# A change to a kernel

A Trainium2 kernel in raw Bass. Each change is traced through the code before it is run; then its result is given, and at the end why.

## The inputs

From the reference program:

~~~python
kernel_name = 'mk_vit_tower_cls_d1_tok_img1024_r4_2dd9b1'
~~~

The reference program's inputs, by name, type and shape:

~~~text
x: float32 [16, 3, 256, 256]
cls_tok: float32 [1, 1, 256]
L0_tok_scharr: float32 [2, 1, 3, 3]
L0_attn_W_qkv: float32 [256, 768]
L0_attn_W_out: float32 [256, 256]
L0_ffn_ln1_w: float32 [256]
L0_ffn_ln2_w: float32 [256]
L0_ffn_wqkv: float32 [384, 256]
L0_ffn_wo: float32 [256, 256]
L0_ffn_gate_w: float32 [8, 256]
L0_ffn_w13: float32 [8, 1024, 256]
L0_ffn_w2: float32 [8, 256, 512]
~~~

## The kernel

This version passes the check below. Parts that the changes do not touch are left out, as marked.

~~~python
from contextlib import ExitStack
import numpy as np
import concourse.bass as bass
from concourse import mybir
P = 128
ALU = mybir.AluOpType
ACT = mybir.ActivationFunctionType
AX = mybir.AxisListType
F32 = mybir.dt.float32
F32R = mybir.dt.float32r
BF16 = mybir.dt.bfloat16
I32 = mybir.dt.int32
U32 = mybir.dt.uint32
B, C3, HW = 16, 3, 256
D = 256
NT = HW // P
KT = D // P
NH, HD = 16, 16
NKV = 4
# ... lines 20 to 23 left out
PAIRS = NH // 2
QC = P + 2
SC = QC + 2 * P + 2
KC = 2 * P + 2
TC = 3 * P
# ... lines 29 to 40 left out
def constants():
# ... lines 42 to 52 left out
    ms, mt = [], []
    for a in range(2):
# ... lines 55 to 57 left out
        ms.append(grow(np.concatenate([c0, see(q0, s0), c1, see(q1, s0), see(q1, s1)], 1)))
        mt.append(grow(np.concatenate([see(m, k), see(m + P, k), see(m + P, k + P)], 1)))
    mask_s = np.stack(ms, 1)
    mask_t = np.stack(mt, 1)
# ... lines 62 to 64 left out
    rope = np.stack([np.cos(ang), np.sin(ang)], 1).astype(np.float32)
# ... lines 66 to 75 left out
    return {"c_shift": shifts, "c_ident": ident, "c_masks": mask_s, "c_maskt": mask_t,
            "c_rope": rope, "c_prefix": prefix, "c_small": small}
def vit_tower(nc, x, cls_tok, scharr, wqkv1, wout1, ln1, ln2, wqkv2, wo2, gate, w13, w2,
              c_shift, c_ident, c_masks, c_maskt, c_rope, c_prefix, c_small, out):
    hs = nc.dram_tensor("hs", [DUMP + 2 * P, D], F32, kind="Internal").ap()
    ys = nc.dram_tensor("ys", [MT * P, D], F32, kind="Internal").ap()
    rs = nc.dram_tensor("rs", [B, P, NT * D], F32, kind="Internal").ap()
# ... lines 83 to 87 left out
    def sem(name):
        if name not in sems:
            sems[name] = root.enter_context(nc.semaphore(name))
        return sems[name]
    def sb(ctx, name, shape, dt=F32):
        return ctx.enter_context(nc.sbuf_tensor(name, shape, dt))
    with root:
# ... lines 95 to 100 left out
        cls_res = sb(root, "cls_res", [P, D])
        unit = [root.enter_context(nc.psum_tensor(f"unit{n}", [P, 2, 512], F32)) for n in range(2)]
        bank = [unit[n // 2][:, n % 2] for n in range(4)]
        bank += [root.enter_context(nc.psum_tensor(f"bank{n}", [P, 512], F32))[:] for n in range(4, 8)]
# ... lines 105 to 107 left out
        identb = sb(A, "identb", [P, P], BF16)
        mask_s = sb(A, "mask_s", [P, 2, SC], BF16)
        mask_t = sb(A, "mask_t", [P, 2, TC], BF16)
        rope = sb(A, "rope", [P, 2, NT, 8])
# ... lines 112 to 115 left out
        w_qkv1 = sb(A, "w_qkv1", [P, KT, 3 * D])
        w_out1 = sb(A, "w_out1", [P, KT, D])
        w_qkv2 = sb(A, "w_qkv2", [P, KT, 384])
        w_out2 = sb(A, "w_out2", [P, KT, D])
        w_gate = sb(A, "w_gate", [P, KT, NE])
        vc = [sb(A, f"vc{a}", [P, NH, HD + 1]) for a in range(2)]
        prob = [sb(A, f"prob{n}", [P, 2, TC]) for n in range(2)]
        stage = sb(A, "stage", [P, 1024])
# ... lines 124 to 126 left out
        for s in range(2):
            z = Slot()
            slots.append(z)
            z.s = s
            z.xin = sb(A, f"xin{s}", [P, NT, C3, HW])
            z.gray = sb(A, f"gray{s}", [P, NT, HW + 2])
            z.halo = sb(A, f"halo{s}", [6, NT, HW])
            z.h0 = sb(A, f"h0{s}", [P, NT, D])
            z.tmp = sb(A, f"tmp{s}", [P, NT, D])
            z.y = sb(A, f"y{s}", [P, NT, D])
            z.hn = sb(A, f"hn{s}", [P, NT, D])
            z.yT = sb(A, f"yT{s}", [P, KT, 2 * P])
            z.xn = z.hn
            z.res = sb(A, f"res{s}", [P, NT, D])
            z.qhl = sb(A, f"qhl{s}", [P, 2, 2, 2 * P], F32R)
            z.khl = sb(A, f"khl{s}", [P, 2, 2, 2 * P], F32R)
            z.v = [sb(A, f"v1{s}", [P, NT, NH, HD + 1]), sb(A, f"v2{s}", [P, NT, NKV, HD + 1])]
# ... lines 144 to 146 left out
            z.osum = sb(A, f"osum{s}", [P, NT, NH, HD + 1])
            z.ocls = z.osum
            z.rden = sb(A, f"rden{s}", [P, NT, NH])
            z.mx = sb(A, f"mx{s}", [P, NT, NH])
            z.scls = sb(A, f"scls{s}", [P, NT, NH])
# ... lines 152 to 155 left out
            z.st = sb(A, f"st{s}", [P, NT, 2])
# ... lines 157 to 171 left out
            z.qst = sb(A, f"qst{s}", [66, NH, 2 * P], F32R)
            z.kst = [sb(A, f"kst0{s}", [66, NH, KC], F32R), sb(A, f"kst1{s}", [66, NKV, KC], F32R)]
# ... lines 174 to 176 left out
        w2s = sb(M, "w2s", [P, FT, NE, D])
# ... lines 178 to 187 left out
        zrow = sb(M, "zrow", [P, D])
# ... lines 189 to 193 left out
        xt = [sb(M, f"xt{n}", [P, D]) for n in range(2)]
# ... lines 195 to 197 left out
        guT = [sb(M, f"guT{n}", [P, FT, P]) for n in range(2)]
        yo = [sb(M, f"yo{n}", [P, D]) for n in range(2)]
        fr = [sb(M, f"fr{n}", [P, NT, D]) for n in range(2)]
        fy = [sb(M, f"fy{n}", [P, NT, 2, D]) for n in range(2)]
        fw = [sb(M, f"fw{n}", [P, NT, 2]) for n in range(2)]
        fidx = [sb(M, f"fidx{n}", [P, NT, 2], I32) for n in range(2)]
# ... lines 204 to 231 stand in the diff
                "qkv2": ["qkv2a", "qkv2b"], "qk2": ["tr_q2", "tr_k2"], "mt1": ["mt2"], "tr_o2": ["tr_o2"],
                "out2": ["out2"], "tr_x": ["tr_x"], "lgt": ["lgt"], "rank": ["rank"]}
        class Part:
            def __init__(self, order, uses_before, own_before, turns):
                self.order = order
                self.uses = [(s, g) for _, s, stage in order for g in USES.get(stage, [])]
                self.uses_before, self.own_before = uses_before, own_before
                self.turns, self.place, self.i = turns, {}, 0
        first = Part(FIRST, 0, 0, 1)
        body = Part(BODY, len(first.uses), FIRST_OWN, ITERS - 1)
        last = Part(LAST, body.uses_before + body.turns * len(body.uses),
                    body.own_before + body.turns * BODY_OWN, 1)
        assert len(body.uses) % 2 == 0
        at = [first]
        def go_through(eng, stages):
            def steps(part, i):
                at[0] = part
                for ahead, s, stage in part.order:
                    if stage in stages:
                        stages[stage](i + ahead if ahead else i, s)
            steps(first, -1)
            with eng.Fori(0, ITERS - 1) as i:
                body.i = i
                steps(body, i)
            steps(last, ITERS - 1)
# ... lines 257 to 260 left out
        def gbank(s, g):
            return bank[6 + use_before(s, g) % 2]
        def order_of(i, s, a):
            return i * 4 + 2 * a + s
# ... lines 265 to 271 left out
        def tile(t):
            return slice(t, t + 1) if isinstance(t, int) else bass.ds(t, 1)
        def wait_met(eng, which, value):
            if not (isinstance(value, int) and value <= 0):
                eng.wait_ge(which, value)
        def written(i, s, g):
            return sem("g_written"), turn(len(body.uses)) + use_before(s, g) + 1
        def read_sem(s, g):
            return sem(f"bank{6 + use_before(s, g) % 2}_read")
        def read(i, s, g):
            return read_sem(s, g), turn(len(body.uses) // 2) + use_before(s, g) // 2 + 1
        def g_free(pe, i, s, g):
            wait_met(pe, read_sem(s, g), turn(len(body.uses) // 2) + use_before(s, g) // 2)
        CLS = ["load", "shift_ok", "bn", "aggr", "var", "pow", "ln", "tr", "trc", "qkv", "kh", "kl", "vcopy",
               "kdma", "tro", "troc", "out", "res",
               "bn2", "aggr2", "var2", "pow2", "va2", "vb2", "pow2b", "y2", "hn2", "tr2", "tr2c", "qkv2", "qkv2c",
               "trk", "kh2", "kl2", "vcopy2", "kdma2", "tro2", "troc2", "out2", "x2", "res2",
               "bn3", "aggr3", "sq3", "var3", "pow3", "xn3", "tr3", "tr3c", "lgt", "lgtc",
               "max", "midx", "midf", "dif", "exp", "den", "w0", "w1", "oh0", "oh1", "cnt", "rank0", "pose", "posm",
# ... lines 291 to 293 left out
        def cstep(ins, name, check=[0]):
# ... lines 295 to 297 left out
        def _(sp):
            n_const = 0
            for dst, src in ((small[:], c_small), (ident[:], c_ident), (shift[:], c_shift), (rope[:], c_rope),
                             (w_qkv1[:], wqkv1), (w_out1[:], wout1), (w_qkv2[:], wqkv2), (w_out2[:], wo2),
                             (w_gate[:], gate), (lnw[:, 0], ln1), (lnw[:, 1], ln2),
                             (stage[:, 0:2 * SC], c_masks.rearrange("p a c -> p (a c)")),
# ... lines 304 to 314 left out
            sp.dma_start(stage[:, 0:2 * TC], c_maskt.rearrange("p a c -> p (a c)")).then_inc(sem("stage2"), 16)
            sp.wait_ge(sem("mask_t_cast"), 1)
            sp.dma_start(stage[:, 0:2 * P], c_prefix).then_inc(sem("stage3"), 16)
            for a in range(2):
# ... lines 319 to 323 left out
                for z in slots:
                    for part, row in ((0, 0), (1, 16), (0, 32), (1, 48)):
                        src = kd[a][part].rearrange("m (h d) q -> d (m h) q", d=HD)[:, 0:KV_HEADS[a], 0:2]
                        sp.dma_start(z.kst[a][row:row + 16, :, 0:2].bitcast(F32), src).then_inc(sem("kcls"), 16)
            def load(i, s):
                z = slots[s]
                wait_met(sp, sem("gray"), i * 2 + s - 1)
# ... lines 331 to 333 left out
            def halo(i, s):
                z = slots[s]
                sp.wait_ge(sem("gray"), i * 2 + s + 1)
                for dx in range(3):
                    sp.dma_start(z.halo[dx:dx + 1, 1], z.gray[P - 1:P, 0, dx:dx + HW]).then_inc(sem(f"halo{s}"), 16)
                    sp.dma_start(z.halo[3 + dx:4 + dx, 0], z.gray[0:1, 1, dx:dx + HW]).then_inc(sem(f"halo{s}"), 16)
            def stack(i, s, a):
                z = slots[s]
                sp.wait_ge(*read(i, s, ("q1", "tr_q2")[a]))
                sp.dma_start(qd[s].rearrange("a m p q -> p (a m) q"),
                             z.qhl[:].rearrange("p a m q -> p (a m) q").bitcast(F32)).then_inc(sem(f"qd{s}"), 16)
                sp.wait_ge(*read(i, s, ("k1", "tr_k2")[a]))
# ... lines 346 to 349 left out
                for part, row in ((0, 0), (0, 16), (1, 32), (1, 48)):
                    sp.dma_start(z.qst[row:row + 16].bitcast(F32),
                                 qd[s][part].rearrange("m (h d) q -> d (m h) q", d=HD)).then_inc(sem(f"qst{a}{s}"), 16)
                sp.wait_ge(sem(f"kd{s}"), 16 * (2 * i + a + 1))
                for part, row in ((0, 0), (1, 16), (0, 32), (1, 48)):
                    src = kd[s][part].rearrange("m (h d) q -> d (m h) q", d=HD)[:, 0:KV_HEADS[a]]
                    sp.dma_start(z.kst[a][row:row + 16, :, 2:KC].bitcast(F32), src).then_inc(sem(f"kst{a}{s}"), 16)
            def maxrows(i, s, a):
                z = slots[s]
                sp.wait_ge(*read(i, s, f"mt{a + 1}"))
                sp.dma_start(md[s], z.mT[:]).then_inc(sem(f"md{s}"), 16)
                sp.wait_ge(sem(f"md{s}"), 16 * (2 * i + a + 1))
                sp.dma_start(z.qst[64:66].bitcast(F32), md[s].rearrange("(a h) q -> a h q", a=2))\
# ... lines 363 to 368 left out
            go_through(sp, {"load": load, "gray": halo, "qk1": lambda i, s: stack(i, s, 0),
                            "mt0": lambda i, s: maxrows(i, s, 0), "qk2": lambda i, s: stack(i, s, 1),
                            "mt1": lambda i, s: maxrows(i, s, 1), "xn": residual})
# ... lines 372 to 387 left out
            def move(t, n, load=True):
                if load:
# ... lines 390 to 402 left out
            move(MT - 3, 1, load=False)
            move(MT - 2, 0, load=False)
            move(MT - 1, 1, load=False)
# ... lines 406 to 424 left out
        def _(pool):
            pool_engine.append(pool)
            pool.memset(edgew[:], 0.0).then_inc(sem("edgew_clear"), 1)
            for z in slots:
                pool.memset(z.gray[:], 0.0).then_inc(sem("cleared"), 1)
# ... lines 430 to 432 left out
            steps = 8
            for part in (slots[0].kst[0][64:66], slots[1].kst[0][64:66], slots[0].kst[1][64:66],
                         slots[1].kst[1][64:66], vc[0][:], vc[1][:]):
                pool.wait_ge(sem("cleared"), steps)
                pool.memset(part if part.dtype == F32 else part.bitcast(F32), 1.0).then_inc(sem("cleared"), 1)
                steps += 1
            for n, name in enumerate(("res_saved0", "res_saved1", "fo0", "fo1",
# ... lines 440 to 451 left out
            for k in range(2):
                pool.indirect_dma_start(out=hs, out_offset=bass.IndirectOffsetOnAxis(ap=Z.pos[:, 0, k:k + 1], axis=0),
                                        in_=Z.xn[:, 0], in_offset=None).then_inc(sem(f"scat{k}"), 16)
            def rope_half(i, s):
                z = slots[s]
                pool.wait_ge(*read(i, s, "qkv2b"))
                x1, x2 = z.qkv[:, :, 0:20, 0:8], z.qkv[:, :, 0:20, 8:16]
                co = rope[:, 0].unsqueeze(2).broadcast_to([P, NT, 20, 8])
                si = rope[:, 1].unsqueeze(2).broadcast_to([P, NT, 20, 8])
# ... lines 461 to 466 left out
                pool.tensor_copy(z.v[1][:, :, :, 0:HD], z.qkv[:, :, 20:24, :]).then_inc(sem("v2"), 1)
            def class_value(i, s, a):
                z = slots[s]
                pool.wait_ge(sem("pcls"), order_of(i, s, a) + 1)
# ... lines 471 to 473 left out
            def scatter(i, s):
                z = slots[s]
                wait_apart(pool, sem("pos"), i * 2 + s + 1, 1)
                for t in range(NT):
                    for k in range(2):
                        pool.indirect_dma_start(
                            out=hs, out_offset=bass.IndirectOffsetOnAxis(ap=z.pos[:, t, k:k + 1], axis=0),
                            in_=z.xn[:, t], in_offset=None).then_inc(sem(f"scat{s}"), 16)
            go_through(pool, {
                "sum1": lambda i, s: rsqrt(slots[s].va[:], slots[s].rstd[:], (sem("va1"), i * 2 + s + 1), (sem("rstd1"), 1)),
                "out1": lambda i, s: rsqrt(slots[s].va[:], slots[s].rstd[:], (sem("va2"), i * 2 + s + 1), (sem("rstd2"), 1)),
                "norm2": lambda i, s: rsqrt(slots[s].vb[:], slots[s].rr[:], (sem("vb2"), i * 2 + s + 1), (sem("rr2"), 1)),
                "out2": lambda i, s: rsqrt(slots[s].va[:], slots[s].rr[:], (sem("va3"), i * 2 + s + 1), (sem("rr3"), 1)),
                "mt0": lambda i, s: class_value(i, s, 0), "mt1": lambda i, s: class_value(i, s, 1),
                "rope": rope_half, "scatter": scatter})
# ... lines 489 to 509 left out
        def _(act):
# ... lines 511 to 514 left out
            fb = bank[6]
            for (name, before) in (("trc", "tr"), ("troc", "tro"), ("tr2c", "tr2"), ("qkv2c", "qkv2"),
# ... lines 517 to 522 left out
            act.activation(Z.ew[:, 0, 0:1], Z.ew[:, 0, 0:1], ACT.Exp).then_inc(sem("cls"), 1)
# ... lines 524 to 530 left out
                act.wait_ge(*written(i, s, g))
                act.activation(dst, src, ACT.Copy, scale=scale).then_inc(read_sem(s, g), 1)
            def high(i, s, a, g, key, dst, src, scale):
                act.wait_ge(*written(i, s, g))
                act.activation(dst, src, ACT.Copy, scale=scale).then_inc(sem(f"{key}hi{a}"), 1)
            def class_weight(i, s, a):
                z = slots[s]
# ... lines 538 to 548 stand in the diff
                high(i, s, 0, "q1", "q", slots[s].qhl[:, 0], full(s, "q1"), 0.25)
                high(i, s, 0, "k1", "k", slots[s].khl[:, 0], full(s, "k1"), 1.0)
            def values1(i, s):
                act.wait_ge(*written(i, s, "v1"))
                for t in range(NT):
                    ins = act.activation(slots[s].v[0][:, t, :, 0:HD],
                                         full(s, "v1")[:, t].rearrange("p (h d) -> p h d", h=NH), ACT.Copy)
                ins.then_inc(read_sem(s, "v1"), 1)
            def rows2(i, s):
                for t, g in enumerate(("qkv2a", "qkv2b")):
# ... lines 559 to 561 left out
                high(i, s, 1, "tr_k2", "k", slots[s].khl[0:64, 0, 0], gbank(s, "tr_k2")[0:64, 0:256], 1.0)
            def second_share(i, s):
                z = slots[s]
                act.wait_ge(sem("dtop"), i * 2 + s + 1)
                act.activation(z.ew[:, :, 0], z.ew[:, :, 0], ACT.Exp).then_inc(sem("etop"), 1)
            share = {"conv": edges, "qk1": high1, "v1": values1, "qkv2": rows2, "qk2": high2, "lgt": second_share}
            for g in ("tr_y1", "tr_o1", "tr_y2", "tr_o2", "tr_x"):
# ... lines 569 to 575 stand in the diff
                act.wait_ge(sem("tr_e"), t + 1)
                act.activation(xT[n][:], bank[0][:, 0:2 * P], ACT.Copy).then_inc(sem("xT"), 1)
            def expert_hidden_T(t, n):
                act.wait_ge(sem("tr_g"), t + 1)
                act.activation(guT[n][:], bank[6][:], ACT.Copy).then_inc(sem("guT"), 1)
            def expert_silu(t, n):
                act.wait_ge(sem("up"), t + 1)
                act.activation(sg[n][:], bank[2 + 2 * n][:], ACT.Silu).then_inc(sem("silu"), 1)
            def expert_step(t, n, ahead=True):
                expert_hidden_T(t - 1, 1 - n)
                expert_silu(t, n)
                if ahead:
# ... lines 588 to 596 left out
            expert_step(MT - 1, 1, ahead=False)
            expert_hidden_T(MT - 1, 1)
        @block.tensor
        def _(pe):
# ... lines 601 to 603 left out
            def cmm(name, before, groups):
                after(pe, before)
                for dst, pairs in groups:
                    for n, (lt, rh) in enumerate(pairs):
                        ins = pe.matmul(dst, lt, rh, start=(n == 0), stop=(n == len(pairs) - 1))
                ins.then_inc(sem("cls"), 1)
            def ctr(name, before, src, cols=(P, P)):
                after(pe, before)
                for n, c in enumerate(cols):
                    ins = pe.transpose(fb[0:c, n * P:(n + 1) * P], src[:, n * P:n * P + c], ident[:])
                ins.then_inc(sem("cls"), 1)
            fb, fc, fd = bank[6], bank[7], bank[4]
            fk = [(Z.yT[:, k, 0:P]) for k in range(KT)]
            ctr("tr", "ln", Z.y[:, 0])
            cmm("qkv", "trc",
                [(fc[:, 0:D], [(fk[k], w_qkv1[:, k, 2 * D:3 * D]) for k in range(KT)])]
                + [(fd[:, m * P:(m + 1) * P], [(w_qkv1[:, k, D + m * P:D + (m + 1) * P], fk[k]) for k in range(KT)])
                   for m in range(2)])
            ctr("tro", "kdma", Z.tmp[:, 0])
            cmm("out", "troc", [(fc[:, 0:D], [(fk[k], w_out1[:, k]) for k in range(KT)])])
            ctr("tr2", "hn2", Z.hn[:, 0])
            pe.wait_ge(sem("scaled_w"), 1)
            cmm("qkv2", "tr2c", [(fb[:, 0:384], [(fk[k], w_qkv2[:, k]) for k in range(KT)])])
# ... lines 627 to 630 left out
            cmm("out2", "troc2", [(fc[:, 0:D], [(fk[k], w_out2[:, k]) for k in range(KT)])])
            ctr("tr3", "xn3", Z.xn[:, 0])
            cmm("lgt", "tr3c", [(fc[:, 0:NE], [(fk[k], w_gate[:, k]) for k in range(KT)])])
# ... lines 634 to 639 left out
            def conv(i, s):
                z = slots[s]
                for f in range(2):
                    g_free(pe, i, s, f"conv{f}")
                    if f == 0:
                        pe.wait_ge(sem("gray"), i * 2 + s + 1)
                    for dx in range(3):
                        pe.matmul(gbank(s, f"conv{f}")[:], band[:, f, dx], z.gray[:, :, dx:dx + HW],
# ... lines 648 to 650 left out
                    pe.matmul(gbank(s, f"conv{f}")[:], edgew[:, f], z.halo[:], start=False, stop=True)\
                        .then_inc(sem("g_written"), 1)
# ... lines 653 to 659 left out
                ins.then_inc(sem("g_written"), 1)
# ... lines 661 to 665 left out
                                        w[:, k, c0 + m * P:c0 + (m + 1) * P], slots[s].yT[:, k],
                                        start=(k == 0), stop=(k == KT - 1))
                ins.then_inc(sem("g_written"), 1)
            def project(i, s, g, w, c0):
                g_free(pe, i, s, g)
                for t in range(NT):
                    for k in range(KT):
# ... lines 673 to 699 stand in the diff
                pe.wait_ge(sem("nm"), order_of(i, s, a) + 1)
                for t in range(NT):
                    ins = pe.transpose(gbank(s, f"mt{a + 1}")[0:32, t * P:(t + 1) * P],
                                       z.nm[:, t].rearrange("p a h -> p (a h)").bitcast(F32), ident[:])
                ins.then_inc(sem("g_written"), 1)
            def values(i, s, a, p):
                z = slots[s]
                rep = (1, NH // NKV)[a]
                pe.wait_ge(sem("exp"), order_of(i, s, a) * PAIRS + p + 1)
                for u in range(2):
                    h = 2 * p + u
                    w = prob[p % 2][:, u]
                    c = slice(h * (HD + 1), (h + 1) * (HD + 1))
                    pe.matmul(bank[4][:, c], w[:, 0:P], z.v[a][:, 0, h // rep], start=True, stop=True)
# ... lines 714 to 745 stand in the diff
                        pe.wait_ge(*read(i, s, "tr_y2"))
                    g_free(pe, i, s, g)
                    for k in range(KT):
                        ins = pe.matmul(gbank(s, g)[:, 0:384], slots[s].yT[:, k, t * P:(t + 1) * P], w_qkv2[:, k],
                                        start=(k == 0), stop=(k == KT - 1))
                    ins.then_inc(sem("g_written"), 1)
            def turned_T(i, s):
# ... lines 753 to 757 left out
                rot = z.rot[:].rearrange("p t h d -> p t (h d)")
                for m in range(2):
                    for t in range(NT):
                        ins = pe.transpose(gbank(s, "tr_q2")[:, m * 2 * P + t * P:m * 2 * P + (t + 1) * P],
                                           rot[:, t, m * P:(m + 1) * P], ident[:])
                ins.then_inc(sem("g_written"), 1)
# ... lines 764 to 771 stand in the diff
                pe.wait_ge(*read(i, s, f"tr_o{a + 1}"))
                project(i, s, f"out{a + 1}", (w_out1, w_out2)[a], 0)
            def logits(i, s):
                pe.wait_ge(*read(i, s, "tr_x"))
                g_free(pe, i, s, "lgt")
                for t in range(NT):
                    for k in range(KT):
                        ins = pe.matmul(gbank(s, "lgt")[:, t * NE:(t + 1) * NE],
                                        slots[s].yT[:, k, t * P:(t + 1) * P], w_gate[:, k],
                                        start=(k == 0), stop=(k == KT - 1))
                ins.then_inc(sem("g_written"), 1)
            def ranks(i, s):
                z = slots[s]
                g_free(pe, i, s, "rank")
                pe.wait_ge(sem("pick"), i * 2 + s + 1)
                gb = gbank(s, "rank")
                pe.matmul(gb[:, 0:NE], prefix[:, 0], z.pick[:, 0], start=True, stop=True)
                for c in (1, 2):
                    pe.matmul(gb[:, c * NE:(c + 1) * NE], prefix[:, c - 1], z.pick[:, 1], start=True, stop=False)
# ... lines 791 to 797 stand in the diff
                     "qkv2": project_qkv2, "qk2": turned_T,
                     "tr_o2": lambda i, s: tr(i, s, "tr_o2", slots[s].tmp, "on1"),
                     "out2": lambda i, s: project_out(i, s, 1),
                     "tr_x": lambda i, s: tr(i, s, "tr_x", slots[s].xn, "xn"), "lgt": logits, "rank": ranks}
# ... lines 802 to 808 stand in the diff
            pe.wait_ge(sem("w13_scaled"), KT * NE)
            pe.wait_ge(sem("w2"), 16)
            def expert_of(t):
                return pe.value_load(tile_i[0:1, 0, t], min_val=0, max_val=NE - 1)
            def turn_tokens(t, n, buffer_use):
                pe.wait_ge(sem(f"xt{n}"), 16 * buffer_use)
                for k in range(KT):
                    ins = pe.transpose(bank[0][:, k * P:(k + 1) * P], xt[n][:, k * P:(k + 1) * P], ident[:])
                ins.then_inc(sem("tr_e"), 1)
            def up(t, n):
                e = expert_of(tile(t))
                pe.wait_ge(sem("xT"), t + 1)
                for half in range(2):
                    for k in range(KT):
                        ins = pe.matmul(bank[2 + 2 * n + half][:], xT[n][:, k],
# ... lines 824 to 826 left out
            def turn_hidden(t, n):
                pe.wait_ge(sem("gu"), t + 1)
                for f in range(FT):
                    ins = pe.transpose(bank[6][:, f * P:(f + 1) * P], gu[n][:, f * P:(f + 1) * P], ident[:])
                ins.then_inc(sem("tr_g"), 1)
            def down(t, n):
                e = expert_of(tile(t))
                pe.wait_ge(sem("guT"), t + 1)
                for f in range(FT):
                    ins = pe.matmul(bank[(1, 7)[n]][:, 0:D], guT[n][:, f], w2s[:, f, bass.ds(e, 1), :],
# ... lines 837 to 856 left out
        def _(dve):
# ... lines 858 to 863 left out
            dve.tensor_copy(mask_s[:].rearrange("p a c -> p (a c)"), stage[:, 0:2 * SC]).then_inc(sem("mask_s_cast"), 1)
            dve.tensor_copy(identb[:], ident[:]).then_inc(sem("masks"), 1)
            dve.wait_ge(sem("stage2"), 16)
            dve.tensor_copy(mask_t[:].rearrange("p a c -> p (a c)"), stage[:, 0:2 * TC]).then_inc(sem("mask_t_cast"), 1)
            dve.wait_ge(sem("stage3"), 16)
            dve.tensor_copy(prefix[:].rearrange("p a c -> p (a c)"), stage[:, 0:2 * P]).then_inc(sem("masks"), 2)
# ... lines 870 to 889 left out
            def cstats(x, n):
                d("bn" + n, dve.bn_stats, Z.bn[:, 0], x)
                d("aggr" + n, dve.bn_aggr, Z.st[:, 0], Z.bn[:, 0])
            cstats(Z.h0[:, 0], "")
            d("var", dve.tensor_scalar, Z.va[:, 0:1], Z.st[:, 0, 1:2], EPS, None, ALU.add)
            d("ln", dve.tensor_scalar, Z.y[:, 0], Z.h0[:, 0], Z.st[:, 0, 0:1], Z.rstd[:, 0:1], ALU.subtract, ALU.mult)
            kps = bank[4][:, 0:2 * P].rearrange("p (m q) -> p m q", m=2)[:, :, 0:2]
            d("kh", dve.tensor_copy, Z.khl[:, 0, :, 0:2], kps)
            d("kl", dve.tensor_tensor, Z.khl[:, 1, :, 0:2], kps, Z.khl[:, 0, :, 0:2].bitcast(F32), ALU.subtract)
            vps = bank[7][:, 0:D].rearrange("p (h d) -> p h d", h=NH)
            d("vcopy", dve.tensor_copy, vc[0][:, :, 0:HD], vps)
            d("kdma", dve.tensor_copy, Z.tmp[:, 0].rearrange("p (h d) -> p h d", h=NH), vc[0][:, :, 0:HD])
            d("res", dve.tensor_tensor, Z.h0[:, 0], Z.h0[:, 0], bank[7][:, 0:D], ALU.add)
            cstats(Z.h0[:, 0], "2")
            d("var2", dve.tensor_scalar, Z.va[:, 0:1], Z.st[:, 0, 1:2], EPS, None, ALU.add)
            d("va2", dve.tensor_tensor, Z.vb[:, 0:1], Z.rstd[:, 0:1], Z.rstd[:, 0:1], ALU.mult)
            d("vb2", dve.tensor_scalar, Z.vb[:, 0:1], Z.vb[:, 0:1], Z.st[:, 0, 1:2], EPS, ALU.mult, ALU.add)
            d("y2", dve.tensor_scalar, Z.y[:, 0], Z.h0[:, 0], Z.st[:, 0, 0:1], Z.rstd[:, 0:1], ALU.subtract, ALU.mult)
            d("hn2", dve.tensor_scalar, Z.hn[:, 0], Z.y[:, 0], Z.rr[:, 0:1], None, ALU.mult)
            kps2 = bank[4][0:64, 0:2]
# ... lines 910 to 915 left out
            d("x2", dve.tensor_tensor, Z.y[:, 0], Z.y[:, 0], bank[7][:, 0:D], ALU.add)
            d("res2", dve.tensor_tensor, cls_res[:], Z.y[:, 0], Z.h0[:, 0], ALU.add)
            cstats(Z.y[:, 0], "3")
            d("sq3", dve.tensor_tensor, Z.vb[:, 0:1], Z.st[:, 0, 0:1], Z.st[:, 0, 0:1], ALU.mult)
            d("var3", dve.tensor_scalar, Z.va[:, 0:1], Z.vb[:, 0:1], Z.st[:, 0, 1:2], EPS, ALU.add, ALU.add)
            d("xn3", dve.tensor_scalar, Z.xn[:, 0], Z.y[:, 0], Z.rr[:, 0:1], None, ALU.mult)
            ro = route[:, RT - 1]
            d("lgtc", dve.tensor_copy, Z.lg[:, 0], bank[7][:, 0:NE])
# ... lines 924 to 948 left out
            def gray(i, s):
                z = slots[s]
                dve.wait_ge(sem(f"xin{s}"), 32 * (i + 1))
                g = z.gray[:, :, 1:HW + 1]
# ... lines 953 to 958 left out
                dve.scalar_tensor_tensor(out=g, in0=z.xin[:, :, 2], scalar=GRAY[2], in1=g, op0=ALU.mult,
                                         op1=ALU.add).then_inc(sem("gray"), 1)
            def stats(i, s, n, x, ready):
# ... lines 962 to 967 left out
                for t in range(NT):
                    ins = dve.bn_aggr(z.st[:, t], z.bn[:, t])
                ins.then_inc(*made(s, f"st_{n}"))
                dve.wait_ge(*own(i, s, f"st_{n}"))
            def lowpart(i, s, a, g, key, dst, src, hi, scale):
                dve.wait_ge(sem(f"{key}hi{a}"), i * 2 + s + 1)
                dve.scalar_tensor_tensor(out=dst, in0=src, scalar=scale, in1=hi.bitcast(F32), op0=ALU.mult,
# ... lines 975 to 991 stand in the diff
                    dve.wait_ge(*own(i, s, f"nmh{a}"))
                    dve.scalar_tensor_tensor(out=z.nm[:, :, 1], in0=z.mx[:], scalar=-1.0,
                                             in1=z.nm[:, :, 0].bitcast(F32), op0=ALU.mult, op1=ALU.subtract)\
                        .then_inc(sem("nm"), 1)
            def outputs(i, s, a):
                z = slots[s]
                nth = order_of(i, s, a)
                dve.wait_ge(sem("pv"), (nth + 1) * PAIRS)
                dve.wait_ge(sem("ocls"), (nth + 1) * NT)
                for t in range(NT):
                    dve.tensor_tensor(z.osum[:, t].rearrange("p h d -> p (h d)"), bank[4 + t][:, 0:NH * (HD + 1)],
                                      z.ocls[:, t].rearrange("p h d -> p (h d)"), ALU.add).then_inc(sem("osum"), 1)
                dve.wait_ge(sem("osum"), (nth + 1) * NT)
                dve.reciprocal(z.rden[:], z.osum[:, :, :, HD]).then_inc(*made(s, f"rden{a}"))
                dve.wait_ge(*own(i, s, f"rden{a}"))
                dve.tensor_tensor(z.tmp[:].rearrange("p t (h d) -> p t h d", h=NH), z.osum[:, :, :, 0:HD],
                                  z.rden[:].unsqueeze(3).broadcast_to([P, NT, NH, HD]), ALU.mult)\
                    .then_inc(sem(f"on{a}"), 1)
            def sum1(i, s):
                z = slots[s]
                dve.wait_ge(*read(i, s, "conv0"))
                dve.wait_ge(*read(i, s, "conv1"))
                dve.tensor_tensor(z.h0[:], z.h0[:], z.tmp[:], ALU.add).then_inc(sem("h0"), 1)
                stats(i, s, 1, z.h0, (sem("h0"), i * 2 + s + 1))
                dve.tensor_scalar(z.va[:], z.st[:, :, 1], EPS, None, ALU.add).then_inc(sem("va1"), 1)
            def norm1(i, s):
                z = slots[s]
                dve.wait_ge(sem("rstd1"), i * 2 + s + 1)
                for t in range(NT):
                    ins = dve.tensor_scalar(z.y[:, t], z.h0[:, t], z.st[:, t, 0:1], z.rstd[:, t:t + 1],
# ... lines 1022 to 1027 left out
            def sum2(i, s):
                z = slots[s]
                dve.wait_ge(*written(i, s, "out1"))
                dve.tensor_tensor(z.h0[:], z.h0[:], full(s, "out1"), ALU.add).then_inc(read_sem(s, "out1"), 1)
                stats(i, s, 2, z.h0, read(i, s, "out1"))
                dve.tensor_scalar(z.va[:], z.st[:, :, 1], EPS, None, ALU.add).then_inc(sem("va2"), 1)
            def norm2(i, s):
# ... lines 1035 to 1037 left out
                for t in range(NT):
                    ins = dve.tensor_scalar(z.y[:, t], z.h0[:, t], z.st[:, t, 0:1], z.rstd[:, t:t + 1],
# ... lines 1040 to 1042 left out
                dve.tensor_tensor(z.vb[:], z.vb[:], z.st[:, :, 1], ALU.mult).then_inc(*made(s, "vs"))
                dve.wait_ge(*own(i, s, "vs"))
                dve.tensor_scalar(z.vb[:], z.vb[:], EPS, None, ALU.add).then_inc(sem("vb2"), 1)
            def norm3(i, s):
# ... lines 1047 to 1050 left out
                for t in range(NT):
                    ins = dve.tensor_scalar(z.hn[:, t], z.y[:, t], z.rr[:, t:t + 1], None, ALU.mult)
                ins.then_inc(sem("hn"), 1)
            def rope_first(i, s):
                z = slots[s]
                dve.wait_ge(*read(i, s, "qkv2b"))
                x1, x2 = z.qkv[:, :, 0:20, 0:8], z.qkv[:, :, 0:20, 8:16]
                co = rope[:, 0].unsqueeze(2).broadcast_to([P, NT, 20, 8])
                si = rope[:, 1].unsqueeze(2).broadcast_to([P, NT, 20, 8])
# ... lines 1060 to 1070 left out
            def sum3(i, s):
                z = slots[s]
                dve.wait_ge(*written(i, s, "out2"))
                dve.tensor_tensor(z.y[:], z.y[:], full(s, "out2"), ALU.add).then_inc(read_sem(s, "out2"), 1)
                stats(i, s, 3, z.y, read(i, s, "out2"))
                dve.tensor_tensor(z.vb[:], z.st[:, :, 0], z.st[:, :, 0], ALU.mult).then_inc(*made(s, "ms"))
                dve.wait_ge(*own(i, s, "ms"))
                dve.scalar_tensor_tensor(out=z.va[:], in0=z.vb[:], scalar=EPS, in1=z.st[:, :, 1], op0=ALU.add,
# ... lines 1079 to 1081 left out
            def norm4(i, s):
                z = slots[s]
                dve.wait_ge(sem("rr3"), i * 2 + s + 1)
                for t in range(NT):
                    ins = dve.tensor_scalar(z.xn[:, t], z.y[:, t], z.rr[:, t:t + 1], None, ALU.mult)
                ins.then_inc(sem("xn"), 1)
            def choose(i, s):
                z = slots[s]
                dve.wait_ge(*written(i, s, "lgt"))
                dve.tensor_copy(z.lg[:], gbank(s, "lgt")[:, 0:NT * NE].rearrange("p (t e) -> p t e", t=NT))\
                    .then_inc(read_sem(s, "lgt"), 1)
                wait_apart(dve, *read(i, s, "lgt"), 0)
# ... lines 1094 to 1111 left out
            def rank(i, s):
# ... lines 1113 to 1119 left out
                dve.wait_ge(*written(i, s, "rank"))
                gb = gbank(s, "rank")
# ... lines 1122 to 1125 left out
                dve.tensor_tensor(counts[:], counts[:], gb[:, 2 * NE:3 * NE], ALU.add).then_inc(read_sem(s, "rank"), 1)
# ... lines 1127 to 1129 left out
                dve.tensor_reduce(z.ro[:, :, 2:4], z.rsel[:], AX.X, ALU.add).then_inc(*made(s, "ro_r"))
                dve.wait_ge(*own(i, s, "ro_r"))
                dve.wait_ge(*read(i, s, "rank"))
                dve.wait_ge(*own(i, s, "w1"))
                dve.scalar_tensor_tensor(out=z.posf[:], in0=z.ro[:, :, 0:2], scalar=float(REGION), in1=z.ro[:, :, 2:4],
                                         op0=ALU.mult, op1=ALU.add).then_inc(*made(s, "posf"))
                dve.tensor_copy(route[:, bass.ds((i * 2 + s) * NT, NT), :], z.ro[:]).then_inc(sem("routed"), 1)
                dve.wait_ge(*own(i, s, "posf"))
                dve.tensor_copy(z.pos[:], z.posf[:]).then_inc(sem("pos"), 1)
            share = {"gray": gray, "sum1": sum1, "norm1": norm1, "qk1": low1, "out1": sum2, "norm2": norm2,
                     "hn": norm3, "rope": rope_first, "qk2": low2, "out2": sum3, "xn": norm4, "lgt": choose,
# ... lines 1141 to 1147 stand in the diff
            for s in range(2):
                dve.wait_ge(sem("routed"), B)
                dve.wait_ge(sem(f"scat{s}"), 64 * ITERS + 16)
                dve.wait_ge(sem(f"res_saved{s}"), 16 * ITERS + 1)
            link(dve.tensor_tensor(gt[:], counts[:].unsqueeze(2).broadcast_to([P, NE, 33]),
                                   small[:, 8:41].unsqueeze(1).broadcast_to([P, NE, 33]), ALU.is_gt))
            link(dve.tensor_reduce(nt[:], gt[:], AX.X, ALU.add))
# ... lines 1155 to 1164 left out
            link(dve.tensor_reduce(tile_e[:], over[:, 1:NE].rearrange("p e j -> p j e"), AX.X, ALU.add))
            link(dve.tensor_tensor(over[:, 1:NE], over[:, 1:NE],
                                   nt[:, 0:NE - 1].unsqueeze(2).broadcast_to([P, NE - 1, MT]), ALU.mult))
            link(dve.tensor_reduce(tile_s[:], over[:, 1:NE].rearrange("p e j -> p j e"), AX.X, ALU.add))
# ... lines 1169 to 1181 left out
            link(dve.tensor_reduce(yposf[:].rearrange("p t k -> p (t k)"), eqs[:], AX.X, ALU.add))
# ... lines 1183 to 1191 left out
            def hidden(t, n):
                dve.wait_ge(sem("silu"), t + 1)
                dve.tensor_tensor(gu[n][:], sg[n][:], bank[3 + 2 * n][:], ALU.mult).then_inc(sem("gu"), 1)
            def expert_out(t, n, stored=None):
# ... lines 1196 to 1198 left out
                dve.tensor_copy(yo[n][:], bank[(1, 7)[n]][:, 0:D]).then_inc(sem("yo"), 1)
# ... lines 1200 to 1239 left out
def kernel(**inputs):
# ... lines 1241 to 1246 left out
    arrays = {
# ... lines 1248 to 1254 left out
        "w2": np.ascontiguousarray(g["L0_ffn_w2"].transpose(2, 0, 1).reshape(FT, P, NE, D).transpose(1, 0, 2, 3)),
# ... lines 1256 to 1259 left out
    for name, a in arrays.items():
        a = np.ascontiguousarray(a)
        in_map[f"in_{name}"] = a
        args.append(nc.dram_tensor(f"in_{name}", a.shape, _mybir.dt.from_np(a.dtype), kind="ExternalInput").ap())
    args.append(nc.dram_tensor("out_0", (B, HW + 1, D), _mybir.dt.float32, kind="ExternalOutput").ap())
# ... lines 1265 to 1267 left out
~~~

## The check

Each version is built for the chip and then run in the instruction-level simulator with its race detector on. The run must end, and the outputs must be finite and agree with the reference within bounds. A version can fail by a data race, a semaphore race, a deadlock, NaN or inf, wrong values, a read of memory that it has not written, or a refusal by the build. The simulator fills memory that was never written with NaN and refuses most reads of bytes that still belong to an earlier tile. The race detector takes semaphore waits and drains, with what follows from them, as order. Queue order serves between TensorE's matmuls and transposes, except in the row-tile case below; on another engine it does not order a compute instruction's write after an earlier compute instruction's read, whatever the distance. It also counts as data races, when nothing orders them, two engines on one PSUM bank and 32-partition quadrant, reads included; two matmuls from different row tiles of one tiling mode into one bank and quadrant; and two Pool instructions in which different Q7 cores both read or both write the same 16 partitions, the cores being counted from each operand's start partition. A wait on an engine's compute instruction covers its earlier compute instructions. Most reads of SBUF or PSUM bytes last written under another tensor's name are refused, padding included.

## Change 1, to the kernel above

~~~diff
--- before.py
+++ after.py
@@ -204,28 +204,27 @@
         fo = [sb(M, f"fo{n}", [P, NT, D]) for n in range(2)]
         M.close()
         block = root.enter_context(nc.Block())
-        FRONT = ["load", "gray", "conv", "sum1", "norm1", "tr_y1", "qk1", "v1"]
-        MIDDLE = ["o1", "tr_o1", "out1", "norm2", "hn", "tr_y2", "qkv2", "rope", "qk2"]
-        BACK = ["o2", "tr_o2", "out2", "xn", "tr_x", "lgt", "rank", "scatter"]
-        ATTEND = [[f"s{n}{a}" for n in range(4)] + [f"mt{a}"] + [f"st{n}{a}" for n in range(4)] + [f"pv{a}"]
+        FRONT = ["load", "gray", "conv", "sum1", "norm1", "tr_y1", "v1", "qk1"]
+        ATTEND = [[f"s{n}{a}" for n in range(PAIRS)] + [f"mt{a}"] + [f"st{n}{a}" for n in range(PAIRS)] + [f"pv{a}"]
                   for a in range(2)]
-        SPREAD_8 = (1, 1, 1, 1, 2, 1, 1, 0, 0, 0)
-        SPREAD_9 = (1, 1, 1, 2, 2, 1, 1, 0, 0, 0)
-        SPREAD_16 = (2, 2, 1, 3, 3, 2, 2, 1, 0, 0)
-        def beside(run, rest, spread):
-            assert len(run) == len(spread) and len(rest) == sum(spread), (len(run), len(rest))
+        BETWEEN_MIDDLE = {0: ["o1"], 1: ["tr_o1"], 2: ["out1"], 3: ["norm2"], 4: ["hn"], 5: ["tr_y2"], 7: ["qkv2"],
+                          8: ["rope"], 9: ["qk2"]}
+        BETWEEN_BACK = {0: ["o2"], 1: ["tr_o2"], 2: ["out2"], 3: ["xn"], 4: ["tr_x"], 5: ["lgt"], 6: ["rank"],
+                        7: ["scatter"]}
+        BETWEEN_FRONT = {0: ["load"], 2: ["gray"], 3: ["conv"], 4: ["sum1"], 5: ["norm1"], 6: ["tr_y1"], 7: ["v1"],
+                         8: ["qk1"]}
+        assert sorted(sum(BETWEEN_FRONT.values(), [])) == sorted(FRONT)
+        def run(ahead, s, a, others):
             mixed = []
-            for x, n in zip(run, spread):
-                mixed += [x] + rest[:n]
-                rest = rest[n:]
+            for n, stage in enumerate(ATTEND[a]):
+                mixed.append((ahead, s, stage))
+                for turns, steps in others:
+                    mixed += [(turns, 1 - s, x) for x in steps.get(n, [])]
             return mixed
-        def run(ahead, s, stages):
-            return [(ahead, s, g) for g in stages]
-        BODY = (beside(run(0, 1, ATTEND[0]), run(0, 0, MIDDLE), SPREAD_9)
-                + beside(run(0, 0, ATTEND[1]), run(0, 1, MIDDLE), SPREAD_9)
-                + beside(run(0, 1, ATTEND[1]), run(0, 0, BACK) + run(1, 0, FRONT), SPREAD_16)
-                + beside(run(1, 0, ATTEND[0]), run(0, 1, BACK) + run(1, 1, FRONT), SPREAD_16))
-        FIRST = run(1, 0, FRONT) + beside(run(1, 0, ATTEND[0]), run(1, 1, FRONT), SPREAD_8)
+        BODY = (run(0, 1, 0, [(0, BETWEEN_MIDDLE)]) + run(0, 0, 1, [(0, BETWEEN_MIDDLE)])
+                + run(0, 1, 1, [(0, BETWEEN_BACK), (1, BETWEEN_FRONT)])
+                + run(1, 0, 0, [(0, BETWEEN_BACK), (1, BETWEEN_FRONT)]))
+        FIRST = [(1, 0, x) for x in FRONT] + run(1, 0, 0, [(1, BETWEEN_FRONT)])
         LAST = [x for x in BODY if x[0] == 0]
         USES = {"conv": ["conv0", "conv1"], "tr_y1": ["tr_y1"], "qk1": ["q1", "k1"], "v1": ["v1"],
                 "mt0": ["mt1"], "tr_o1": ["tr_o1"], "out1": ["out1"], "tr_y2": ["tr_y2"],
@@ -538,11 +537,10 @@
                 take(i, s, f"mt{a + 1}", z.mT[:], gbank(s, f"mt{a + 1}")[0:32, 0:2 * P])
                 act.wait_ge(sem("dcls"), order_of(i, s, a) + 1)
                 act.activation(z.pcls[:], z.pcls[:], ACT.Exp).then_inc(sem("pcls"), 1)
-            def exponentials(i, s, a, part):
-                for p in (2 * part, 2 * part + 1):
-                    act.wait_ge(sem("st"), order_of(i, s, a) * PAIRS + p + 1)
-                    wait_met(act, sem("pv"), order_of(i, s, a) * PAIRS + p - 1)
-                    act.activation(prob[p % 2][:], unit[p % 2][:, :, 0:TC], ACT.Exp).then_inc(sem("exp"), 1)
+            def exponentials(i, s, a, p):
+                act.wait_ge(sem("st"), order_of(i, s, a) * PAIRS + p + 1)
+                wait_met(act, sem("pv"), order_of(i, s, a) * PAIRS + p - 1)
+                act.activation(prob[p % 2][:], unit[p % 2][:, :, 0:TC], ACT.Exp).then_inc(sem("exp"), 1)
             def full(s, g):
                 return gbank(s, g)[:].rearrange("p (k q) -> p k q", k=2)
             def high1(i, s):
@@ -569,7 +567,7 @@
                 share[g] = lambda i, s, g=g: take(i, s, g, slots[s].yT[:], full(s, g))
             for a in range(2):
                 share[f"mt{a}"] = lambda i, s, a=a: class_weight(i, s, a)
-                for n in range(4):
+                for n in range(PAIRS):
                     share[f"st{n}{a}"] = lambda i, s, a=a, n=n: exponentials(i, s, a, n)
             go_through(act, share)
             def expert_copy_in(t, n):
@@ -673,27 +671,26 @@
                         ins = pe.matmul(gbank(s, g)[:, t * D:(t + 1) * D], slots[s].yT[:, k, t * P:(t + 1) * P],
                                         w[:, k, c0:c0 + D], start=(k == 0), stop=(k == KT - 1))
                 ins.then_inc(sem("g_written"), 1)
-            def scores(i, s, a, part):
+            def scores(i, s, a, p):
                 z = slots[s]
                 rep = (1, NH // NKV)[a]
                 units = order_of(i, s, a) * PAIRS
-                if part == 0:
+                if p == 0:
                     pe.wait_ge(sem(f"qst{a}{s}"), 16 * 4 * (i + 1))
                     pe.wait_ge(sem(f"kst{a}{s}"), 16 * 4 * (i + 1))
-                for p in (2 * part, 2 * part + 1):
-                    if p < 2:
-                        wait_met(pe, sem("exp"), units - 1 + p)
-                    else:
-                        pe.wait_ge(sem("max"), units + p - 1)
-                    for u in range(2):
-                        h = 2 * p + u
-                        o = bank[2 * (p % 2) + u]
-                        pe.matmul(o[:, 0:SC], identb[:], mask_s[:, a], start=True, stop=False)
-                        pe.matmul(o[:, 0:QC], z.qst[0:64, h, 0:P], z.kst[a][0:64, h // rep, 0:QC],
-                                  start=False, stop=False)
-                        ins = pe.matmul(o[:, QC:SC], z.qst[0:64, h, P:2 * P], z.kst[a][0:64, h // rep, :],
-                                        start=False, stop=True)
-                    ins.then_inc(sem("s"), 1)
+                if p < 2:
+                    wait_met(pe, sem("exp"), units - 1 + p)
+                else:
+                    pe.wait_ge(sem("max"), units + p - 1)
+                for u in range(2):
+                    h = 2 * p + u
+                    o = bank[2 * (p % 2) + u]
+                    pe.matmul(o[:, 0:SC], identb[:], mask_s[:, a], start=True, stop=False)
+                    pe.matmul(o[:, 0:QC], z.qst[0:64, h, 0:P], z.kst[a][0:64, h // rep, 0:QC],
+                              start=False, stop=False)
+                    ins = pe.matmul(o[:, QC:SC], z.qst[0:64, h, P:2 * P], z.kst[a][0:64, h // rep, :],
+                                    start=False, stop=True)
+                ins.then_inc(sem("s"), 1)
             def maxima_T(i, s, a):
                 z = slots[s]
                 g_free(pe, i, s, f"mt{a + 1}")
@@ -714,32 +711,31 @@
                     pe.matmul(bank[5][:, c], w[:, P:2 * P], z.v[a][:, 0, h // rep], start=True, stop=False)
                     ins = pe.matmul(bank[5][:, c], w[:, 2 * P:TC], z.v[a][:, 1, h // rep], start=False, stop=True)
                 ins.then_inc(sem("pv"), 1)
-            def scores_T(i, s, a, part):
+            def scores_T(i, s, a, p):
                 z = slots[s]
                 rep = (1, NH // NKV)[a]
                 units = order_of(i, s, a) * PAIRS
-                if part == 0:
+                if p == 0:
                     pe.wait_ge(sem(f"mrow{a}{s}"), 16 * (i + 1))
-                for p in (2 * part, 2 * part + 1):
-                    if p < 2:
-                        pe.wait_ge(sem("max"), units + PAIRS - 1 + p)
-                    else:
-                        pe.wait_ge(sem("exp"), units + p - 1)
-                    for u in range(2):
-                        h = 2 * p + u
-                        o = bank[2 * (p % 2) + u]
-                        pe.matmul(o[:, 0:TC], identb[:], mask_t[:, a], start=True, stop=False)
-                        pe.matmul(o[:, 0:2 * P], z.kst[a][0:66, h // rep, 2:P + 2], z.qst[0:66, h],
-                                  start=False, stop=False)
-                        ins = pe.matmul(o[:, 2 * P:TC], z.kst[a][0:66, h // rep, P + 2:KC], z.qst[0:66, h, P:2 * P],
-                                        start=False, stop=True)
-                    ins.then_inc(sem("st"), 1)
-                    if p == 1:
-                        wait_met(pe, sem("osum"), order_of(i, s, a) * NT)
-                        if a == 1:
-                            pe.wait_ge(sem("v2"), i * 2 + s + 1)
-                    if p >= 1:
-                        values(i, s, a, p - 1)
+                if p < 2:
+                    pe.wait_ge(sem("max"), units + PAIRS - 1 + p)
+                else:
+                    pe.wait_ge(sem("exp"), units + p - 1)
+                for u in range(2):
+                    h = 2 * p + u
+                    o = bank[2 * (p % 2) + u]
+                    pe.matmul(o[:, 0:TC], identb[:], mask_t[:, a], start=True, stop=False)
+                    pe.matmul(o[:, 0:2 * P], z.kst[a][0:66, h // rep, 2:P + 2], z.qst[0:66, h],
+                              start=False, stop=False)
+                    ins = pe.matmul(o[:, 2 * P:TC], z.kst[a][0:66, h // rep, P + 2:KC], z.qst[0:66, h, P:2 * P],
+                                    start=False, stop=True)
+                ins.then_inc(sem("st"), 1)
+                if p == 1:
+                    wait_met(pe, sem("osum"), order_of(i, s, a) * NT)
+                    if a == 1:
+                        pe.wait_ge(sem("v2"), i * 2 + s + 1)
+                if p >= 1:
+                    values(i, s, a, p - 1)
             def project_qkv2(i, s):
                 for t, g in enumerate(("qkv2a", "qkv2b")):
                     if t == 0:
@@ -764,8 +760,10 @@
                 for t in range(NT):
                     ins = pe.transpose(gbank(s, "tr_k2")[0:64, t * P:(t + 1) * P], rot[:, t, D:D + 64], ident[:])
                 ins.then_inc(sem("g_written"), 1)
+            def project_v1(i, s):
+                pe.wait_ge(*read(i, s, "tr_y1"))
+                project(i, s, "v1", w_qkv1, 2 * D)
             def project_qk1(i, s):
-                pe.wait_ge(*read(i, s, "tr_y1"))
                 project_T(i, s, "q1", w_qkv1, 0)
                 project_T(i, s, "k1", w_qkv1, D)
             def project_out(i, s, a):
@@ -791,7 +789,7 @@
                     ins = pe.matmul(gb[:, c * NE:(c + 1) * NE], prefix[:, 1], z.pick[:, 0], start=False, stop=True)
                 ins.then_inc(sem("g_written"), 1)
             share = {"conv": conv, "tr_y1": lambda i, s: tr(i, s, "tr_y1", slots[s].y, "ln1"),
-                     "qk1": project_qk1, "v1": lambda i, s: project(i, s, "v1", w_qkv1, 2 * D),
+                     "qk1": project_qk1, "v1": project_v1,
                      "tr_o1": lambda i, s: tr(i, s, "tr_o1", slots[s].tmp, "on0"),
                      "out1": lambda i, s: project_out(i, s, 0),
                      "tr_y2": lambda i, s: tr(i, s, "tr_y2", slots[s].hn, "hn"),
@@ -802,7 +800,7 @@
             for a in range(2):
                 share[f"mt{a}"] = lambda i, s, a=a: maxima_T(i, s, a)
                 share[f"pv{a}"] = lambda i, s, a=a: values(i, s, a, PAIRS - 1)
-                for n in range(4):
+                for n in range(PAIRS):
                     share[f"s{n}{a}"] = lambda i, s, a=a, n=n: scores(i, s, a, n)
                     share[f"st{n}{a}"] = lambda i, s, a=a, n=n: scores_T(i, s, a, n)
             go_through(pe, share)
@@ -975,17 +973,16 @@
                                          op1=ALU.subtract).then_inc(read_sem(s, g), 1)
             def full(s, g):
                 return gbank(s, g)[:].rearrange("p (k q) -> p k q", k=2)
-            def maxima(i, s, a, part):
+            def maxima(i, s, a, p):
                 z = slots[s]
                 units = order_of(i, s, a) * PAIRS
-                for p in (2 * part, 2 * part + 1):
-                    dve.wait_ge(sem("s"), units + p + 1)
-                    o = unit[p % 2]
-                    heads = slice(2 * p, 2 * p + 2)
-                    dve.tensor_copy(z.scls[:, :, heads].rearrange("p t h -> p h t"), o[:, :, 0:QC + 1:QC])
-                    dve.tensor_reduce(z.mx[:, 0, heads], o[:, :, 0:QC], AX.X, ALU.max)
-                    dve.tensor_reduce(z.mx[:, 1, heads], o[:, :, QC:SC], AX.X, ALU.max).then_inc(sem("max"), 1)
-                if part == 3:
+                dve.wait_ge(sem("s"), units + p + 1)
+                o = unit[p % 2]
+                heads = slice(2 * p, 2 * p + 2)
+                dve.tensor_copy(z.scls[:, :, heads].rearrange("p t h -> p h t"), o[:, :, 0:QC + 1:QC])
+                dve.tensor_reduce(z.mx[:, 0, heads], o[:, :, 0:QC], AX.X, ALU.max)
+                dve.tensor_reduce(z.mx[:, 1, heads], o[:, :, QC:SC], AX.X, ALU.max).then_inc(sem("max"), 1)
+                if p == PAIRS - 1:
                     dve.wait_ge(sem("max"), units + PAIRS)
                     dve.tensor_scalar(z.nm[:, :, 0], z.mx[:], -1.0, None, ALU.mult).then_inc(*made(s, f"nmh{a}"))
                     dve.tensor_tensor(z.pcls[:], z.scls[:], z.mx[:], ALU.subtract).then_inc(sem("dcls"), 1)
@@ -1141,7 +1138,7 @@
                      "rank": rank}
             for a in range(2):
                 share[f"o{a + 1}"] = lambda i, s, a=a: outputs(i, s, a)
-                for n in range(4):
+                for n in range(PAIRS):
                     share[f"s{n}{a}"] = lambda i, s, a=a, n=n: maxima(i, s, a, n)
             go_through(dve, share)
             assert len(first.place) == FIRST_OWN and len(body.place) == BODY_OWN, (len(first.place), len(body.place))
~~~

### Trace

1. The diff, in order.
- Schedule: `FRONT` puts `v1` before `qk1`. `ATTEND` has 18 entries (`s0..s7`, `mt`, `st0..st7`, `pv`). `beside` and the spreads give way to `BETWEEN_*` tables, so BACK of a slot interleaves with FRONT of its next trip.
- `exponentials` (ACT): one pair per stage; `prob`, `unit`, `st`, `pv`, `exp`. Registration loop to `PAIRS`.
- `scores`, `scores_T` (PE): one pair per stage; banks 0-3, `exp`, `max`, `s`, `st`, `osum`, `v2`.
- The `tr_y1` read wait moves from `project_qk1` to `project_v1`; PE share and loop.
- `maxima` (DVE): one pair per stage, tail at `p == PAIRS - 1`; DVE loop.

2. Table facts. PAIRS = 8, so indices are s0..s7 = 0..7, mt = 8, st0 = 9, pv = 17. All table keys are at most 9, so no stage is dropped. MIDDLE has 9 entries, BACK 8, FRONT 8, each name once. The number of `made` and `USES` entries per part is therefore unchanged, and the `BODY_OWN`, `FIRST_OWN` and even-uses assertions see the same totals. Keys `s{n}{a}` do not collide for n below 8. `order_of` over the body runs is 4i+1, 4i+2, 4i+3, 4i+4, in sequence. FIRST makes 0; LAST keeps 4i+1..4i+3 and both BACKs.

3. Do per-pair stages alter the pair order on any engine? PE s0, s1 wait `exp` at units-1 and units, the preceding run's st6 and st7 on units 0 and 1. s2 waits `max` at units+1, a middle s5 at units+4, s7 at units+6; each names the pair that last used that unit. st0 waits `max` at units+7, st1 at units+8, st7 `exp` at units+6. `values(p-1)` runs after `st_p` and waits `exp` at units+p. ACT's exp p waits `st` p+1 and `pv` p-1. None waits on a later pair; `values(7)` is in `pv`. The `osum` and `v2` wait remains at p = 1, ahead of the first write to banks 4 and 5. Closed.

4. Does `maxima` keep its tail order? At p = 7 it waits `max` at units+8, so all `mx` and `scls` writes are complete before `nm` and `pcls` use them. Closed by that line.

5. Is `yT` covered for `q1` and `k1` once their wait is gone? `project_v1` waits `read(tr_y1)`, and `v1` precedes `qk1` both in FRONT and in the table (7 then 8), on the same PE stream. The uses become tr_y1, v1, mt, q1, k1 in run 3, computed by `use_before` for every engine. `g_free` guards v1 in `project`; `project_T`'s guard is left out but is not edited. ACT reads v1, then mt, then q1 and k1; `lowpart` waits `qhi`/`khi` before the DVE reads the same bank, so no two engines touch it at once. Closed.

6. Run 3 places BACK(i, slot 0) beside FRONT(i+1, slot 0). Order per index: 0: o2, load; 1: tr_o2; 2: out2, gray; 3: xn, conv; 4: tr_x, sum1; 5: lgt, norm1; 6: rank, tr_y1; 7: scatter, v1; 8: qk1. Formerly conv came after scatter. Can ACT's conv copies overwrite `h0` or `tmp` too early? The PE reads `tmp` in tr_o2 before conv, so `g_written` covers it. `sum3` is DVE's last user of the old `h0` (its tail is left out, and norm4 as printed does not read it). `gray` follows `sum3` on DVE, and conv has `pe.wait_ge(sem("gray"), i * 2 + s + 1)`. A wait on an engine's compute instruction covers its earlier compute instructions, so conv's `g_written` carries that order to ACT. Closed.

7. Can `sum1` overwrite `st` or `va` while BACK uses them? `sum3` forms va3 from `st`; Pool waits va3, reads `va` and raises rr3; norm4 has `dve.wait_ge(sem("rr3"), ...)`, ahead of sum1 on DVE. Can norm1 overwrite `z.y` while norm4 still reads it? By the check, queue order on the Vector engine does not order a compute instruction's write after an earlier compute instruction's read, so a wait or an explicit drain is needed. norm4 precedes va1; Pool waits va1 and raises rstd1; norm1 waits rstd1. That wait covers norm4. Closed.

8. Is `yT` overwritten by tr_y1 before logits finish? PE issues lgt at 5 and tr_y1 at 6; ACT's copy waits tr_y1's `g_written`, which covers the lgt matmuls. `xn` is next written by `norm3` a run or more later; its scatter guard lies in left-out lines, with scatter still earlier in the list. `gray` rewrites `z.gray` only after sum3's wait on out2, which PE issued long after the preceding conv; conv's halo matmul was by then done as well.

9. Deadlock in run 3. SP: load waits the preceding gray of the slot (for i+1, value 2i+s+1), already made. halo waits gray (DVE, index 2), which needs xin from load. ACT conv waits PE conv, which needs gray, halo and out2's read by sum3. norm4 waits rr3 from Pool at index 2. PE tr_x waits xn from DVE index 3; DVE s4 waits PE s4, which needs only `max` of s3 or earlier. choose waits lgt, whose yT copy ACT makes at 4. PE rank waits pick from index 5; Pool scatter waits pos from DVE index 6. Every printed wait points at an earlier stage. Closed for printed lines.

10. Index 8 and 9. PE mt waits nm from s7; ACT mt waits dcls from s7; SP maxrows then stack waits q1 and k1 reads, which PE issues before st0. st0 waits mrow from maxrows, which SP issues first. In runs 1 and 2, Pool does class_value and then rope; DVE rope waits ACT's rows at 7; PE issues st0 and then turned_T; qk2 completes before the next run's s0, which waits `qst`. No cycle.

11. FIRST runs FRONT for slot 0 and then slot 0's attention beside slot 1's FRONT, all at trip 0. LAST filters out FRONT and the next attention. `read` and `own` name only uses in the same part in both, so their counts resolve.

12. Weighing: left-out lines could alias scratch between BACK and FRONT, but nothing printed does so harmfully. The riskiest new access is ACT's conv copy over `h0`/`tmp` amid BACK, closed by conv's wait on `gray` behind `sum3`; next is norm1 over `z.y`, closed by rstd1. The forecast is a pass.

Verdict before the run: it passes the check (chance of passing: 86 in 100).

### Result

The version passed the check.

## Why change 1 passed

A near version failed with a data race:

~~~text
RaceCondition: Single-core race (core 0)
WRITE(yT0) without proper synchronization with prior op READ(yT0) which is PE instruction #38, but this WRITE is only synchronized with PE instructions through #37.
Prior Instruction I-1587 :  PE Matmult wait:S[bank7_read]>=1 out=[dt.float32@bank7_set:[[512, 128], [1, 256]]] in=[dt.float32@w_qkv1_set+512:[[1536, 128], [1, 256]], dt.float32@yT0_set:[[512, 128], [1, 128]]] start_tensor_calc=True stop_tensor_calc=False tile_size=(128, 128) tile_position=(0, 0) 
[cut]
~~~

From that version to this one:

~~~diff
--- before.py
+++ after.py
@@ -761,6 +761,8 @@
                     ins = pe.transpose(gbank(s, "tr_k2")[0:64, t * P:(t + 1) * P], rot[:, t, D:D + 64], ident[:])
                 ins.then_inc(sem("g_written"), 1)
+            def project_v1(i, s):
+                pe.wait_ge(*read(i, s, "tr_y1"))
+                project(i, s, "v1", w_qkv1, 2 * D)
             def project_qk1(i, s):
-                pe.wait_ge(*read(i, s, "tr_y1"))
                 project_T(i, s, "q1", w_qkv1, 0)
                 project_T(i, s, "k1", w_qkv1, D)
@@ -788,5 +790,5 @@
                 ins.then_inc(sem("g_written"), 1)
             share = {"conv": conv, "tr_y1": lambda i, s: tr(i, s, "tr_y1", slots[s].y, "ln1"),
-                     "qk1": project_qk1, "v1": lambda i, s: project(i, s, "v1", w_qkv1, 2 * D),
+                     "qk1": project_qk1, "v1": project_v1,
                      "tr_o1": lambda i, s: tr(i, s, "tr_o1", slots[s].tmp, "on0"),
                      "out1": lambda i, s: project_out(i, s, 0),
~~~

The easiest place to break was `v1` moving ahead of `qk1`. Both read `yT`, which ACT fills in the `tr_y1` stage. The wait for that fill stood in `project_qk1`, so the first reader now needs it. `project_v1` issues `pe.wait_ge(*read(i, s, "tr_y1"))` before `project`; `q1` and `k1` follow on the same PE stream and stay covered.

The near version left the wait in `project_qk1`. Its message names a PE Matmult with `w_qkv1_set+512`, which is `2 * D`, so the V projection, reading `yT0` with only `bank7_read>=1`. The code gives the same: in `FIRST` the uses run conv0, conv1, tr_y1, v1, so tr_y1 is on bank 6 and v1 on bank 7. `g_free` for v1 asks for 3 // 2 = 1 read of bank 7, conv1's. The `yT` copy is counted on `bank6_read`, where `read` gives 2. The bank guard therefore cannot stand in for the data wait. The write is synchronized through PE #37, the read is #38; the write is likely ACT's tr_y1 copy, since the cut message does not print it.

The deciding rule comes from the message and the check: a write and a read of the same bytes by two engines need an order between them, here a semaphore wait.

On a chip. No chip run of this version is shown, and a pass in the simulator leaves that open.

The trace in hindsight. The forecast was right. Step 5 decided it: the wait moved to the first reader of `yT`, and the later ones follow it on PE. It did not say why v1's own bank guard would not have been enough. Step 9 is false in "Every printed wait points at an earlier stage": `maxima` waits for `s` at units+p+1, made by PE in the same stage, and `rank` on DVE waits for PE's `rank`. These same-stage waits close no cycle. Steps 6 and 12 took from left-out lines that ACT's conv copies write `h0` and `tmp`; step 6 also rested on the left-out tail of `sum3`, and step 5 on `project_T`'s guard. The pass settles, for the simulator, the open doubts over scratch shared by BACK and FRONT and over deadlock.

To carry over. When a schedule change makes another stage the first reader of a shared buffer, check that the wait for the buffer's fill moved with it; a wait that frees the output PSUM bank may count a different bank's reads.
